# Shorter start-up for the fused reaction-diffusion and FFN kernel: wider first tiles, borrowed buffers, fewer DMAs, work spread over GpSimd and ScalarE

A Trainium2 kernel in raw Bass, reviewed for correctness before it was run.

## The reference

~~~python
import numpy as np
import jax
import jax.numpy as jnp
def _softmax(x, axis=-1):
    return jax.nn.softmax(x, axis=axis)
def _gelu(x):
    return jax.nn.gelu(x, approximate=True)
def _silu(x):
    return jax.nn.silu(x)
def _sigmoid(x):
    return jax.nn.sigmoid(x)
def _layernorm(x, axis=-1, eps=1e-05):
    m = jnp.mean(x, axis=axis, keepdims=True)
    v = jnp.var(x, axis=axis, keepdims=True)
    return (x - m) / jnp.sqrt(v + eps)
def _scatter_add(tgt, idx, src, axis=0):
    return tgt.at[idx].add(src)
def _segment_sum(src, seg, n):
    return jax.ops.segment_sum(src, seg, n)
kernel_name = 'mk_adaln_ffn_d1_seqx_r2_a35757'
def setup_inputs(seed: int=0):
    np.random.seed(seed)
    _w = jnp.asarray
    def _rec_inputs():
        import jax
        import jax.numpy as jnp
        _rk = jax.random.key(seed)
        x = 0.5 + 0.2887 * jax.random.normal(jax.random.fold_in(_rk, 1), (8, 1024, 512), jnp.float32)
        _lenS = 1024 - jax.random.randint(jax.random.fold_in(_rk, 7), (8,), 0, max(1, 1024 // 4) + 1, jnp.int32)
        _lenS2 = 1024 - jax.random.randint(jax.random.fold_in(_rk, 8), (8,), 0, max(1, 1024 // 4) + 1, jnp.int32)
        condB_zX = jax.random.uniform(jax.random.fold_in(_rk, 11), (8,), jnp.float32, 0.0, 0.983423)
        condB_zY = jax.random.uniform(jax.random.fold_in(_rk, 12), (8,), jnp.float32, 0.0, 0.979075)
        condB_zR = jax.random.uniform(jax.random.fold_in(_rk, 13), (8,), jnp.float32, 0.0, 0.9968)
        return (x, condB_zX, condB_zY, condB_zR)
    x, condB_zX, condB_zY, condB_zR = _rec_inputs()
    def _L0_cond_setup():
        import jax, jax.numpy as jnp
        import numpy as np
        key = jax.random.key(seed)
        k1, k2, k3, k4 = jax.random.split(key, 4)
        B, H, W = (64, 512, 512)
        return {'y': jax.random.uniform(k1, (B, H, W), dtype=jnp.float32), 'zX': jax.random.uniform(k2, (B, 1), dtype=jnp.float32), 'zY': jax.random.uniform(k3, (B, 1), dtype=jnp.float32), 'zR': jax.random.uniform(k4, (B, 1), dtype=jnp.float32), 'dx': 1, 'dy': 1}
    _L0_cond_all = _L0_cond_setup()
    _L0_cond_in = {k: v for k, v in _L0_cond_all.items() if k in ()}
    del _L0_cond_all
    def _L0_ffn_setup():
        import jax, jax.numpy as jnp
        import numpy as np
        LORA_DIM = 16
        LORA_TOKEN_INDEX = 1
        B, S, D, H = (4, 1024, 512, 2048)
        key = jax.random.key(seed)
        ks = jax.random.split(key, 6)
        x = jax.random.normal(ks[0], (B, S, D), dtype=jnp.float32)
        W1 = jax.random.normal(ks[1], (H, D), dtype=jnp.float32) * 0.02
        b1 = jnp.zeros((H,), dtype=jnp.float32)
        W2 = jax.random.normal(ks[2], (D, H), dtype=jnp.float32) * 0.02
        b2 = jnp.zeros((D,), dtype=jnp.float32)
        scale = jnp.asarray(0.001, dtype=jnp.float32)
        return {'x': x, 'W1': W1, 'b1': b1, 'W2': W2, 'b2': b2, 'scale': scale}
    _L0_ffn_all = _L0_ffn_setup()
    _L0_ffn_in = {k: v for k, v in _L0_ffn_all.items() if k in ('W1', 'b1', 'W2', 'b2', 'scale')}
    del _L0_ffn_all
    return {'x': x, 'condB_zX': condB_zX, 'condB_zY': condB_zY, 'condB_zR': condB_zR, 'L0_ffn_W1': _L0_ffn_in['W1'], 'L0_ffn_b1': _L0_ffn_in['b1'], 'L0_ffn_W2': _L0_ffn_in['W2'], 'L0_ffn_b2': _L0_ffn_in['b2'], 'L0_ffn_scale': _L0_ffn_in['scale']}
def reference(x, condB_zX, condB_zY, condB_zR, L0_ffn_W1, L0_ffn_b1, L0_ffn_W2, L0_ffn_b2, L0_ffn_scale):
    import jax
    import jax.numpy as jnp
    def _L0_cond_ref(y, zX, zY, zR, dx, dy):
        import jax, jax.numpy as jnp
        import numpy as np
        yp_x = jnp.pad(y, ((0, 0), (0, 0), (1, 1)), mode='reflect')
        lap_x = (yp_x[:, :, :-2] - 2.0 * y + yp_x[:, :, 2:]) / (dx * dx)
        yp_y = jnp.pad(y, ((0, 0), (1, 1), (0, 0)), mode='reflect')
        lap_y = (yp_y[:, :-2, :] - 2.0 * y + yp_y[:, 2:, :]) / (dy * dy)
        du_dt = zX[:, :, None] * lap_x + zY[:, :, None] * lap_y + zR[:, :, None] * y * (1.0 - y)
        return du_dt
    def _L0_ffn_ref(x, W1, b1, W2, b2, scale):
        import jax, jax.numpy as jnp
        import numpy as np
        LORA_DIM = 16
        LORA_TOKEN_INDEX = 1
        B, S, D, H = (4, 1024, 512, 2048)
        Bx, Sx, Dx = x.shape
        Hx = W1.shape[0]
        lt = jax.lax.dynamic_slice_in_dim(x, LORA_TOKEN_INDEX, LORA_DIM, axis=1)
        even = lt[:, ::2, :]
        odd = lt[:, 1::2, :]
        m1 = (even[:, :4, :, None] * odd[:, :4, None, :]).reshape(Bx, Hx, Dx)
        m2 = (even[:, 4:, :, None] * odd[:, 4:, None, :]).reshape(Bx, Dx, Hx)
        h = jnp.einsum('bsd,hd->bsh', x, W1) + scale * jnp.einsum('bsd,bhd->bsh', x, m1) + b1
        h = jax.nn.gelu(h, approximate=False)
        out = jnp.einsum('bsh,oh->bso', h, W2) + scale * jnp.einsum('bsh,boh->bso', h, m2) + b2
        return out
    x = x + _L0_ffn_ref(_L0_cond_ref(x, condB_zX[:, None], condB_zY[:, None], condB_zR[:, None], 1, 1), L0_ffn_W1, L0_ffn_b1, L0_ffn_W2, L0_ffn_b2, L0_ffn_scale)
    return x
_drawn_inputs = setup_inputs
def setup_inputs(seed=0):
    import zlib
    import numpy as np
    out = dict(_drawn_inputs(seed))
    spreads = {'L0_ffn_b1': (0.0, 0.1), 'L0_ffn_b2': (0.0, 0.1)}
    factors = {'condB_zR': 3.461}
    for name, (base, spread) in spreads.items():
        noise = np.random.default_rng([zlib.crc32(name.encode()), seed]).standard_normal(out[name].shape)
        drawn = base * np.exp(spread * noise) if base else spread * noise
        out[name] = jnp.asarray(drawn.astype(out[name].dtype))
    for name, factor in factors.items():
        out[name] = (out[name] * factor).astype(out[name].dtype)
    return out
~~~

## The kernel before

This version passed the check below.

~~~python
import concourse.bass as bass
from concourse import mybir
from contextlib import ExitStack
def adaln_ffn_kernel(nc: bass.Bass, xT, x, zX, zY, zR, w1, b1, w2, b2, scale, out):
    f32 = mybir.dt.float32
    f32r = mybir.dt.float32r
    ALU = mybir.AluOpType
    ACT = mybir.ActivationFunctionType
    B, S, D = 8, 1024, 512
    NH = 2 * B
    NK = 16
    G = NH * NK
    NP = 8
    NST = 3
    DRAM_EP = nc.dram_tensor("ep_scratch", (B * 8, D), f32, kind="Internal").ap()
    def w_step(n):
        b, k = divmod(n, NK)
        return k - 2 if b == 0 else 16 * (2 * b - 1) + 2 + int(1.75 * k)
    def p_step(m):
        H, n = divmod(m, NP)
        return -1 if H == 0 else 16 * (H - 1) + 1 + int(1.7 * n)
    def sc_step(b):
        return -1 if b == 0 else 16 * (2 * b - 2) + 6
    ctx = ExitStack()
    with ctx:
        def sb(name, shape, dt=f32):
            return ctx.enter_context(nc.sbuf_tensor(name, shape, dt))
        def sem(name):
            return ctx.enter_context(nc.semaphore(name))
        Wh = sb("Wh", [128, NK, 1024], f32r)
        Wl = sb("Wl", [128, NK, 1024], f32r)
        yh = sb("yh", [128, 2, 4, 512], f32r)
        yl = sb("yl", [128, 2, 4, 512], f32r)
        gh = sb("gh", [128, 2, 512], f32r)
        gl = sb("gl", [128, 2, 512], f32r)
        stg = sb("stg", [128, NST, 1024])
        EB = sb("EB", [128, 2, 1024])
        xr = sb("xr", [128, 4, 512])
        b2t = sb("b2t", [128, 512])
        X = sb("X", [128, 2, 6, 130])
        T = sb("T", [128, 2, 4, 64])
        XS = sb("XS", [128, 6, 18])
        SC = sb("SC", [128, 2, 4, 8])
        b1t = sb("b1t", [128, NK])
        zt = sb("zt", [128, 5, B])
        zn = sb("zn", [64, 6])
        po = [ctx.enter_context(nc.psum_tensor(f"po{t}", [128, 512], f32)) for t in range(4)]
        ph = [ctx.enter_context(nc.psum_tensor(f"ph{t}", [128, 512], f32)) for t in range(4)]
        s_l1 = sem("s_l1")
        s_l2 = sem("s_l2")
        s_o = sem("s_o")
        s_ge = sem("s_ge")
        s_gh = sem("s_gh")
        s_gl = sem("s_gl")
        s_st = sem("s_st")
        s_wh = sem("s_wh")
        s_wl = sem("s_wl")
        s_af = sem("s_af")
        s_y = sem("s_y")
        s_yh = sem("s_yh")
        s_yl = sem("s_yl")
        s_ev = sem("s_ev")
        s_xb = sem("s_xb")
        s_sc = sem("s_sc")
        s_v = sem("s_v")
        s_ep = sem("s_ep")
        d_c = sem("d_c")
        d_zn = sem("d_zn")
        d_b2 = sem("d_b2")
        d_N = sem("d_N")
        d_ep = sem("d_ep")
        d_xs = sem("d_xs")
        d_st = [sem(f"d_st{i}") for i in range(NST)]
        d_eb = [sem(f"d_eb{i}") for i in range(2)]
        d_X = [sem(f"d_X{i}") for i in range(2)]
        d_xr = [sem(f"d_xr{i}") for i in range(4)]
        d_out = [sem(f"d_out{i}") for i in range(4)]
        N = xr[0:64, 0:3, :]
        nW = xr[0:64, 3, :]
        nA = EB[0:64, 1, 0:512]
        nB = EB[0:64, 1, 512:1024]
        block = ctx.enter_context(nc.Block())
        queue = []
        def at(step, fn):
            queue.append((step, len(queue), fn))
        def rows(dst, b, t0, n, s):
            def src(p0, np_, d0, nd):
                return bass.AP(xT.tensor, (b * D + d0) * S + t0, [[4 * S, np_], [S, nd], [1, n]])
            return [(dst[1:127, :, :], src(1, 126, 3, 6)),
                    (dst[0:1, 1:6, :], src(0, 1, 0, 5)), (dst[0:1, 0:1, :], src(0, 1, 1, 1)),
                    (dst[127:128, 0:5, :], src(127, 1, 507, 5)), (dst[127:128, 5:6, :], src(127, 1, 510, 1))]
        def load_X(i):
            def fn(e):
                H, tile = divmod(i, 4)
                b, t0 = H // 2, (H % 2) * 512 + 128 * tile
                if i >= 2:
                    e.wait_ge(s_y, 2 * (i - 2) + 2)
                lo = 1 if t0 == 0 else 0
                hi = 129 if t0 + 128 == S else 130
                for dst, src in rows(X[:, i % 2, :, lo:hi], b, t0 - 1 + lo, hi - lo, None):
                    e.dma_start(dst, src).then_inc(d_X[i % 2], 16)
            at(-5 if i < 2 else p_step(2 * (i - 2) + 1) + 0.7, fn)
        def load_XS(b):
            def fn(e):
                if b:
                    e.wait_ge(s_sc, b)
                for dst, src in rows(XS[:, :, :], b, 0, 18, None):
                    e.dma_start(dst, src).then_inc(d_xs, 16)
            at(-8 if b == 0 else sc_step(b - 1) + 1.5, fn)
        def load_stg(n):
            def fn(e):
                k = n % NK
                if n >= NST:
                    e.wait_ge(s_wl, n - NST + 1)
                e.dma_start(stg[:, n % NST, 0:512], w1[k]).then_inc(d_st[n % NST], 16)
                e.dma_start(stg[:, n % NST, 512:1024], w2[k]).then_inc(d_st[n % NST], 16)
            at(-6 if n < NST else w_step(n - NST) + 2, fn)
        def load_EB(v):
            def fn(e):
                b, j = divmod(v, 4)
                if v == 0:
                    e.wait_ge(d_ep, 16)
                if v >= 2:
                    e.wait_ge(s_st, 4 * (v - 2) + 4)
                r = 8 * b
                e.dma_start(EB[:, v % 2, 0:512], DRAM_EP[r + j:r + j + 1, :].broadcast_to([128, 512]))\
                 .then_inc(d_eb[v % 2], 16)
                e.dma_start(EB[:, v % 2, 512:1024].rearrange("p (i q) -> p i q", i=4),
                            bass.AP(DRAM_EP.tensor, (r + 4) * D + j * 128, [[0, 128], [D, 4], [1, 128]]))\
                 .then_inc(d_eb[v % 2], 16)
            at(-3 if v < 2 else w_step(4 * (v - 2) + 3) + 1, fn)
        def load_xr(H):
            def fn(e):
                b, t0 = H // 2, (H % 2) * 512
                for t in range(4):
                    if H == 0:
                        e.wait_ge(d_ep, 16)
                    else:
                        e.wait_ge(d_out[t], 16 * H)
                    e.dma_start(xr[:, t, :], x[b, t0 + 128 * t:t0 + 128 * (t + 1), :]).then_inc(d_xr[t], 16)
            at(2 if H == 0 else 16 * H + 4, fn)
        def store(H):
            def fn(e):
                b, t0 = H // 2, (H % 2) * 512
                for t in range(4):
                    e.wait_ge(s_ev, 4 * H + t + 1)
                    e.dma_start(out[b, t0 + 128 * t:t0 + 128 * (t + 1), :], xr[:, t, :]).then_inc(d_out[t], 16)
            at(16 * (H + 1) + 1, fn)
        def load_first(e):
            for b in range(B):
                e.dma_start(N[8 * b:8 * b + 8, :, :].rearrange("p a d -> p (a d)"),
                            bass.AP(x.tensor, b * S * D, [[2 * D, 8], [1, 3 * D]])).then_inc(d_N, 16)
            for i, z in enumerate((zX, zY, zR)):
                e.dma_start(zn[:, i:i + 1], bass.AP(z.tensor, 0, [[1, 8], [0, 8], [1, 1]])).then_inc(d_zn, 16)
            e.dma_start(zn[:, 5:6], bass.AP(scale.tensor, 0, [[0, 64], [1, 1]])).then_inc(d_zn, 16)
            for i, z in enumerate((zX, zY, zR)):
                e.dma_start(zt[:, i, :], bass.AP(z.tensor, 0, [[0, 128], [1, 8]])).then_inc(d_c, 16)
            e.dma_start(b1t[:, :].rearrange("p (j c) -> p j c", j=4),
                        b1.rearrange("(j p c) -> p j c", j=4, c=4)).then_inc(d_c, 16)
            e.dma_start(b2t[:, :], bass.AP(b2.tensor, 0, [[0, 128], [1, 512]])).then_inc(d_b2, 16)
        at(-10, load_first)
        def store_ep(e):
            e.wait_ge(s_ep, 1)
            e.dma_start(DRAM_EP[:, :], N[:, 0, :]).then_inc(d_ep, 16)
        at(-4, store_ep)
        for i in range(4 * NH):
            load_X(i)
        for b in range(B):
            load_XS(b)
        for n in range(B * NK):
            load_stg(n)
        for v in range(4 * B):
            load_EB(v)
        for H in range(NH):
            load_xr(H)
            store(H)
        queue.sort(key=lambda q: q[:2])
        @block.sync
        def _(e):
            for _, _, fn in queue:
                fn(e)
            for t in range(4):
                e.wait_ge(d_out[t], 16 * NH)
        w_at, w_after, p_at, p_after, sc_at = {}, {}, {}, {}, {}
        for n in range(B * NK):
            if w_step(n) >= 0:
                w_at.setdefault(w_step(n), []).append(n)
            w_after.setdefault(max(w_step(n) + 1, 0), []).append(n)
        for m in range(NP, NP * NH):
            p_at.setdefault(p_step(m), []).append(m)
            p_after.setdefault(p_step(m) + 1, []).append(m)
        for b in range(1, B):
            sc_at.setdefault(sc_step(b), []).append(b)
        last = G + 1
        @block.gpsimd
        def _(e):
            e.wait_ge(d_b2, 16)
            for H in range(NH):
                for t in range(4):
                    e.wait_ge(d_xr[t], 16 * (H + 1))
                    e.tensor_tensor(xr[:, t, :], xr[:, t, :], b2t[:, :], ALU.add).then_inc(s_xb, 1)
        @block.tensor
        def _(e):
            def l1(g):
                H, k = divmod(g, NK)
                b, h = divmod(H, 2)
                if k == 0:
                    e.wait_ge(s_yl, NP * (H + 1))
                if h == 0:
                    e.wait_ge(s_wl, NK * b + k + 1)
                if g >= 4:
                    e.wait_ge(s_gl, g - 3)
                for c in range(4):
                    wc = slice(128 * c, 128 * c + 128)
                    e.matmul(ph[g % 4][:, :], Wh[:, k, wc], yh[:, h, c, :], start=(c == 0), stop=False)
                    e.matmul(ph[g % 4][:, :], Wh[:, k, wc], yl[:, h, c, :], start=False, stop=False)
                    mm = e.matmul(ph[g % 4][:, :], Wl[:, k, wc], yh[:, h, c, :], start=False, stop=(c == 3))
                mm.then_inc(s_l1, 1)
            def l2(g):
                H, k = divmod(g, NK)
                e.wait_ge(s_gl, g + 1)
                for t in range(4):
                    if k == 0 and H > 0:
                        e.wait_ge(s_ev, 4 * (H - 1) + t + 1)
                    st = slice(128 * t, 128 * t + 128)
                    e.matmul(po[t][:, :], gh[:, g % 2, st], Wh[:, k, 512:1024], start=(k == 0), stop=False)
                    e.matmul(po[t][:, :], gh[:, g % 2, st], Wl[:, k, 512:1024], start=False, stop=False)
                    mm = e.matmul(po[t][:, :], gl[:, g % 2, st], Wh[:, k, 512:1024], start=False, stop=(k == NK - 1))
                    if k == NK - 1:
                        mm.then_inc(s_o, 1)
                        if t == 3:
                            mm = None
                if mm is not None:
                    mm.then_inc(s_l2, 1)
            for g in range(G + 1):
                if g < G:
                    l1(g)
                if g > 0:
                    l2(g - 1)
        def l2_done(e, g):
            H, k = divmod(g, NK)
            if k == NK - 1:
                e.wait_ge(s_o, 4 * (H + 1))
            else:
                e.wait_ge(s_l2, (NK - 1) * H + k + 1)
        @block.scalar
        def _(e):
            def affine(m):
                H, n = divmod(m, NP)
                tile = 4 * H + n // 2
                e.wait_ge(d_X[tile % 2], 80 * (tile // 2 + 1))
                if m:
                    e.wait_ge(s_yl, m)
                o = 1 + 64 * (n % 2)
                e.activation(T[:, 0, :, :], X[:, tile % 2, 1:5, o:o + 64], ACT.Identity,
                             bias=zt[:, 4, H // 2:H // 2 + 1], scale=zt[:, 3, H // 2:H // 2 + 1]).then_inc(s_af, 1)
            def yhi(m):
                H, n = divmod(m, NP)
                e.wait_ge(s_y, m + 1)
                if n == 0 and H >= 2:
                    e.wait_ge(s_l1, NK * (H - 1))
                e.activation(yh[:, H % 2, :, 64 * n:64 * n + 64], T[:, 0, :, :], ACT.Copy).then_inc(s_yh, 1)
            def whi(n):
                b, k = divmod(n, NK)
                e.wait_ge(s_st, n + 1)
                if b:
                    l2_done(e, NK * (2 * b - 1) + k)
                e.activation(Wh[:, k, :], stg[:, n % NST, :], ACT.Copy).then_inc(s_wh, 1)
            e.wait_ge(d_c, 64)
            e.wait_ge(s_v, 4)
            for m in range(NP):
                affine(m)
                if m == 0:
                    whi(0)
                yhi(m)
            for g in range(last):
                if g < G:
                    e.wait_ge(s_l1, g + 1)
                    e.activation(ph[g % 4][:, :], ph[g % 4][:, :], ACT.Gelu,
                                 bias=b1t[:, g % NK:g % NK + 1]).then_inc(s_ge, 1)
                    e.wait_ge(s_ge, g + 1)
                    if g >= 2:
                        l2_done(e, g - 2)
                    e.activation(gh[:, g % 2, :], ph[g % 4][:, :], ACT.Copy).then_inc(s_gh, 1)
                for n in w_after.get(g, []):
                    if n:
                        whi(n)
                for m in p_after.get(g, []):
                    yhi(m)
                for m in p_at.get(g, []):
                    affine(m)
        @block.vector
        def _(e):
            links = [0]
            def link(ins):
                links[0] += 1
                ins.then_inc(s_v, 1)
            def linked():
                e.wait_ge(s_v, links[0])
            def fold(n):
                b, k = divmod(n, NK)
                j, c = divmod(k, 4)
                v = 4 * b + j
                e.wait_ge(d_st[n % NST], 32 * (n // NST + 1))
                if c == 0:
                    e.wait_ge(d_eb[v % 2], 32 * (v // 2 + 1))
                if k == 0:
                    e.wait_ge(s_sc, b + 1)
                for cd in range(4):
                    sl = slice(128 * cd, 128 * cd + 128)
                    e.scalar_tensor_tensor(stg[:, n % NST, sl], EB[:, v % 2, 128 * c:128 * c + 128],
                                           SC[:, b % 2, cd, j:j + 1], stg[:, n % NST, sl], ALU.mult, ALU.add)
                for i in range(4):
                    sl = slice(512 + 128 * i, 640 + 128 * i)
                    op = e.scalar_tensor_tensor(stg[:, n % NST, sl], EB[:, v % 2, sl],
                                                SC[:, b % 2, c, 4 + i:5 + i], stg[:, n % NST, sl], ALU.mult, ALU.add)
                op.then_inc(s_st, 1)
            def wlo(n):
                e.wait_ge(s_wh, n + 1)
                k = n % NK
                e.tensor_tensor(Wl[:, k, :], stg[:, n % NST, :], Wh[:, k, :].bitcast(f32), ALU.subtract)\
                 .then_inc(s_wl, 1)
            def piece(m):
                H, n = divmod(m, NP)
                b, h = divmod(H, 2)
                tile = 4 * H + n // 2
                x_ = X[:, tile % 2, :, :]
                e.wait_ge(d_X[tile % 2], 80 * (tile // 2 + 1))
                if h == 0 and n == 0:
                    link(e.tensor_copy(x_[:, :, 0:1], x_[:, :, 2:3]))
                if h == 1 and n == 6:
                    link(e.tensor_copy(x_[:, :, 129:130], x_[:, :, 127:128]))
                o = 1 + 64 * (n % 2)
                if m:
                    e.wait_ge(s_y, m)
                link(e.tensor_tensor(T[:, 1, :, :], x_[:, 0:4, o:o + 64], x_[:, 2:6, o:o + 64], ALU.add))
                e.wait_ge(s_af, m + 1)
                link(e.tensor_tensor(T[:, 0, :, :], T[:, 0, :, :], x_[:, 1:5, o:o + 64], ALU.mult))
                linked()
                link(e.scalar_tensor_tensor(T[:, 0, :, :], T[:, 1, :, :], zt[:, 0, b:b + 1], T[:, 0, :, :],
                                            ALU.mult, ALU.add))
                linked()
                link(e.tensor_tensor(T[:, 1, :, :], x_[:, 1:5, o - 1:o + 63], x_[:, 1:5, o + 1:o + 65], ALU.add))
                linked()
                e.scalar_tensor_tensor(T[:, 0, :, :], T[:, 1, :, :], zt[:, 1, b:b + 1], T[:, 0, :, :],
                                       ALU.mult, ALU.add).then_inc(s_y, 1)
            def ylo(m):
                H, n = divmod(m, NP)
                e.wait_ge(s_yh, m + 1)
                sl = slice(64 * n, 64 * n + 64)
                e.tensor_tensor(yl[:, H % 2, :, sl], T[:, 0, :, :], yh[:, H % 2, :, sl].bitcast(f32), ALU.subtract)\
                 .then_inc(s_yl, 1)
            def scalars(b):
                e.wait_ge(d_xs, 80 * (b + 1))
                if b >= 2:
                    e.wait_ge(s_st, NK * (b - 1))
                cen = XS[:, 1:5, 2:17:2]
                o = SC[:, b % 2, :, :]
                tb = T[:, 1, :, 0:8]
                link(e.tensor_scalar(o, cen, zt[:, 3, b:b + 1], zt[:, 4, b:b + 1], ALU.mult, ALU.add))
                link(e.tensor_tensor(tb, XS[:, 0:4, 2:17:2], XS[:, 2:6, 2:17:2], ALU.add))
                linked()
                link(e.tensor_tensor(o, o, cen, ALU.mult))
                linked()
                link(e.scalar_tensor_tensor(o, tb, zt[:, 0, b:b + 1], o, ALU.mult, ALU.add))
                linked()
                link(e.tensor_tensor(tb, XS[:, 1:5, 1:16:2], XS[:, 1:5, 3:18:2], ALU.add))
                linked()
                e.scalar_tensor_tensor(o, tb, zt[:, 1, b:b + 1], o, ALU.mult, ALU.add).then_inc(s_sc, 1)
                e.wait_ge(s_sc, b + 1)
            def glo(g):
                e.wait_ge(s_gh, g + 1)
                e.tensor_tensor(gl[:, g % 2, :], ph[g % 4][:, :], gh[:, g % 2, :].bitcast(f32), ALU.subtract)\
                 .then_inc(s_gl, 1)
            def evac(H):
                for t in range(4):
                    e.wait_ge(s_o, 4 * H + t + 1)
                    e.wait_ge(s_xb, 4 * H + t + 1)
                    e.tensor_tensor(xr[:, t, :], po[t][:, :], xr[:, t, :], ALU.add).then_inc(s_ev, 1)
            def coefficients(z, w):
                link(e.tensor_scalar(z[3], z[2], -1.0, None, ALU.mult))
                link(e.tensor_tensor(z[4], z[0], z[1], ALU.add))
                linked()
                link(e.tensor_scalar(z[4], z[4], -2.0, None, ALU.mult))
                linked()
                link(e.tensor_tensor(z[4], z[4], z[2], ALU.add))
                linked()
            e.wait_ge(d_c, 64)
            coefficients([zt[:, i, :] for i in range(5)], B)
            e.wait_ge(d_zn, 64)
            coefficients([zn[:, i:i + 1] for i in range(5)], 1)
            e.wait_ge(d_N, 16 * B)
            link(e.tensor_tensor(nA, N[:, 0, :], N[:, 2, :], ALU.add))
            link(e.tensor_tensor(nB[:, 1:511], N[:, 1, 0:510], N[:, 1, 2:512], ALU.add))
            link(e.tensor_scalar(nB[:, 0:1], N[:, 1, 1:2], 2.0, None, ALU.mult))
            link(e.tensor_scalar(nB[:, 511:512], N[:, 1, 510:511], 2.0, None, ALU.mult))
            link(e.tensor_scalar(nW, N[:, 1, :], zn[:, 3:4], zn[:, 4:5], ALU.mult, ALU.add))
            linked()
            link(e.tensor_tensor(nW, nW, N[:, 1, :], ALU.mult))
            linked()
            link(e.scalar_tensor_tensor(nW, nB, zn[:, 0:1], nW, ALU.mult, ALU.add))
            linked()
            link(e.scalar_tensor_tensor(nW, nA, zn[:, 1:2], nW, ALU.mult, ALU.add))
            linked()
            e.tensor_scalar(N[:, 0, :].rearrange("p (c q) -> p c q", c=4),
                            nW.rearrange("p (q c) -> p c q", c=4), zn[:, 5:6], None, ALU.mult).then_inc(s_ep, 1)
            scalars(0)
            piece(0)
            fold(0)
            ylo(0)
            wlo(0)
            for m in range(1, NP):
                piece(m)
                ylo(m)
            fold(1)
            for g in range(last):
                if g < G:
                    glo(g)
                if g % NK == 0 and g > 0:
                    evac(g // NK - 1)
                for n in w_after.get(g, []):
                    if n:
                        wlo(n)
                for m in p_after.get(g, []):
                    ylo(m)
                for b in sc_at.get(g, []):
                    scalars(b)
                for n in w_at.get(g, []):
                    fold(n)
                for m in p_at.get(g, []):
                    piece(m)
_INS = ["xT", "x", "zX", "zY", "zR", "w1", "b1", "w2", "b2", "scale"]
def kernel(x, condB_zX, condB_zY, condB_zR, L0_ffn_W1, L0_ffn_b1, L0_ffn_W2, L0_ffn_b2, L0_ffn_scale):
    import numpy as _np
    import concourse.bacc as _bacc
    from concourse import mybir as _mybir
    from concourse.bass_utils import run_bass_kernel_spmd as _run
    x = _np.asarray(x)
    w1 = _np.asarray(L0_ffn_W1).reshape(4, 128, 4, 128, 4).transpose(0, 2, 3, 4, 1).reshape(16, 128, 512)
    w2 = _np.asarray(L0_ffn_W2).reshape(512, 4, 128, 4).transpose(1, 3, 2, 0).reshape(16, 128, 512)
    data = {
        "xT": x.transpose(0, 2, 1), "x": x, "zX": condB_zX, "zY": condB_zY, "zR": condB_zR,
        "w1": w1, "b1": L0_ffn_b1, "w2": w2, "b2": L0_ffn_b2, "scale": _np.asarray(L0_ffn_scale).reshape(1),
    }
    nc = _bacc.Bacc("TRN2", target_bir_lowering=False, num_devices=1)
    arrays, args = {}, []
    for name in _INS:
        a = _np.ascontiguousarray(data[name])
        arrays[f"in_{name}_dram"] = a
        args.append(nc.dram_tensor(f"in_{name}_dram", a.shape, _mybir.dt.from_np(a.dtype), kind="ExternalInput").ap())
    args.append(nc.dram_tensor("out_0_dram", (8, 1024, 512), _mybir.dt.float32, kind="ExternalOutput").ap())
    adaln_ffn_kernel(nc, *args)
    r = _run(nc, [arrays], core_ids=[0])
    return r.results[0]["out_0_dram"]
~~~

## The change

The change shortens the prologue before the first matmul. The first half is computed as four 128-token tiles instead of eight 64-token pieces. GpSimd does the neighbour sums and ScalarE the affine term. Idle buffers (`T`, `b2t`, `stg`, `xr`) serve as tile temporaries until their real use begins. Each tile of `x` now takes three DMAs instead of five, the three condition vectors are stacked into one input, the first weight loads move to the ScalarE queue, and a dummy Gelu brings in the activation table early.

~~~diff
--- before.py
+++ after.py
@@ -1,8 +1,8 @@
 import concourse.bass as bass
 from concourse import mybir
 from contextlib import ExitStack
-def adaln_ffn_kernel(nc: bass.Bass, xT, x, zX, zY, zR, w1, b1, w2, b2, scale, out):
+def adaln_ffn_kernel(nc: bass.Bass, xT, x, z, w1, b1, w2, b2, scale, out):
     f32 = mybir.dt.float32
     f32r = mybir.dt.float32r
     ALU = mybir.AluOpType
     ACT = mybir.ActivationFunctionType
@@ -14,9 +14,9 @@
     NST = 3
     DRAM_EP = nc.dram_tensor("ep_scratch", (B * 8, D), f32, kind="Internal").ap()
     def w_step(n):
         b, k = divmod(n, NK)
-        return k - 2 if b == 0 else 16 * (2 * b - 1) + 2 + int(1.75 * k)
+        return k - 3 if b == 0 else 16 * (2 * b - 1) + 2 + int(1.75 * k)
     def p_step(m):
         H, n = divmod(m, NP)
         return -1 if H == 0 else 16 * (H - 1) + 1 + int(1.7 * n)
     def sc_step(b):
@@ -41,8 +41,10 @@
         T = sb("T", [128, 2, 4, 64])
         XS = sb("XS", [128, 6, 18])
         SC = sb("SC", [128, 2, 4, 8])
         b1t = sb("b1t", [128, NK])
+        scr = sb("scr", [128, 4, 8])
+        junk = sb("junk", [128, 1])
         zt = sb("zt", [128, 5, B])
         zn = sb("zn", [64, 6])
         po = [ctx.enter_context(nc.psum_tensor(f"po{t}", [128, 512], f32)) for t in range(4)]
         ph = [ctx.enter_context(nc.psum_tensor(f"ph{t}", [128, 512], f32)) for t in range(4)]
@@ -63,8 +65,12 @@
         s_xb = sem("s_xb")
         s_sc = sem("s_sc")
         s_v = sem("s_v")
         s_ep = sem("s_ep")
+        s_na = sem("s_na")
+        s_nw = sem("s_nw")
+        s_ab = sem("s_ab")
+        d_b1 = sem("d_b1")
         d_c = sem("d_c")
         d_zn = sem("d_zn")
         d_b2 = sem("d_b2")
         d_N = sem("d_N")
@@ -78,44 +84,55 @@
         N = xr[0:64, 0:3, :]
         nW = xr[0:64, 3, :]
         nA = EB[0:64, 1, 0:512]
         nB = EB[0:64, 1, 512:1024]
+        def first_tile(i):
+            t4 = lambda a: a.rearrange("p (c s) -> p c s", c=4)
+            if i in (0, 2):
+                t = (T[:, :, :, :].rearrange("p a c s -> p (a c s)"), stg[:, 2, 0:512], stg[:, 2, 512:1024])
+            elif i == 1:
+                t = (b2t[:, :], stg[:, 1, 0:512], stg[:, 1, 512:1024])
+            else:
+                t = (xr[:, 0, :], xr[:, 1, :], xr[:, 2, :])
+            return X[:, i % 2, :, :], [t4(a) for a in t]
         block = ctx.enter_context(nc.Block())
         queue = []
         def at(step, fn):
             queue.append((step, len(queue), fn))
-        def rows(dst, b, t0, n, s):
-            def src(p0, np_, d0, nd):
-                return bass.AP(xT.tensor, (b * D + d0) * S + t0, [[4 * S, np_], [S, nd], [1, n]])
-            return [(dst[1:127, :, :], src(1, 126, 3, 6)),
-                    (dst[0:1, 1:6, :], src(0, 1, 0, 5)), (dst[0:1, 0:1, :], src(0, 1, 1, 1)),
-                    (dst[127:128, 0:5, :], src(127, 1, 507, 5)), (dst[127:128, 5:6, :], src(127, 1, 510, 1))]
+        def rows(dst, b, t0, n):
+            def src(d0, *dims):
+                return bass.AP(xT.tensor, (b * D + d0) * S + t0, [*dims, [1, n]])
+            return [(dst[:, 1:5, :], src(0, [4 * S, 128], [S, 4])),
+                    (dst[1:127, 0:6:5, :], src(3, [4 * S, 126], [5 * S, 2])),
+                    (dst[0:128:127, 0:6:5, :], src(1, [506 * S, 2], [3 * S, 2]))]
         def load_X(i):
             def fn(e):
                 H, tile = divmod(i, 4)
                 b, t0 = H // 2, (H % 2) * 512 + 128 * tile
                 if i >= 2:
                     e.wait_ge(s_y, 2 * (i - 2) + 2)
                 lo = 1 if t0 == 0 else 0
                 hi = 129 if t0 + 128 == S else 130
-                for dst, src in rows(X[:, i % 2, :, lo:hi], b, t0 - 1 + lo, hi - lo, None):
+                for dst, src in rows(X[:, i % 2, :, lo:hi], b, t0 - 1 + lo, hi - lo):
                     e.dma_start(dst, src).then_inc(d_X[i % 2], 16)
-            at(-5 if i < 2 else p_step(2 * (i - 2) + 1) + 0.7, fn)
+            at([-9, -8.5, -6, -5][i] if i < 4 else max(p_step(2 * (i - 2) + 1) + 0.7, 1), fn)
         def load_XS(b):
             def fn(e):
-                if b:
+                if b > 1:
                     e.wait_ge(s_sc, b)
-                for dst, src in rows(XS[:, :, :], b, 0, 18, None):
+                for dst, src in rows(XS[:, :, :], b, 0, 18):
                     e.dma_start(dst, src).then_inc(d_xs, 16)
-            at(-8 if b == 0 else sc_step(b - 1) + 1.5, fn)
+            at(1.5 if b == 1 else sc_step(b - 1) + 1.5, fn)
         def load_stg(n):
             def fn(e):
                 k = n % NK
                 if n >= NST:
                     e.wait_ge(s_wl, n - NST + 1)
+                elif n:
+                    e.wait_ge(s_y, 2 * n + 2 if n == 2 else 4)
                 e.dma_start(stg[:, n % NST, 0:512], w1[k]).then_inc(d_st[n % NST], 16)
                 e.dma_start(stg[:, n % NST, 512:1024], w2[k]).then_inc(d_st[n % NST], 16)
-            at(-6 if n < NST else w_step(n - NST) + 2, fn)
+            at([None, -5.5, -4.5][n] if n < NST else w_step(n - NST) + 2, fn)
         def load_EB(v):
             def fn(e):
                 b, j = divmod(v, 4)
                 if v == 0:
@@ -127,15 +144,15 @@
                  .then_inc(d_eb[v % 2], 16)
                 e.dma_start(EB[:, v % 2, 512:1024].rearrange("p (i q) -> p i q", i=4),
                             bass.AP(DRAM_EP.tensor, (r + 4) * D + j * 128, [[0, 128], [D, 4], [1, 128]]))\
                  .then_inc(d_eb[v % 2], 16)
-            at(-3 if v < 2 else w_step(4 * (v - 2) + 3) + 1, fn)
+            at(-7 if v < 2 else w_step(4 * (v - 2) + 3) + 1, fn)
         def load_xr(H):
             def fn(e):
                 b, t0 = H // 2, (H % 2) * 512
                 for t in range(4):
                     if H == 0:
-                        e.wait_ge(d_ep, 16)
+                        e.wait_ge(s_y, 8)
                     else:
                         e.wait_ge(d_out[t], 16 * H)
                     e.dma_start(xr[:, t, :], x[b, t0 + 128 * t:t0 + 128 * (t + 1), :]).then_inc(d_xr[t], 16)
             at(2 if H == 0 else 16 * H + 4, fn)
@@ -146,29 +163,26 @@
                     e.wait_ge(s_ev, 4 * H + t + 1)
                     e.dma_start(out[b, t0 + 128 * t:t0 + 128 * (t + 1), :], xr[:, t, :]).then_inc(d_out[t], 16)
             at(16 * (H + 1) + 1, fn)
         def load_first(e):
-            for b in range(B):
-                e.dma_start(N[8 * b:8 * b + 8, :, :].rearrange("p a d -> p (a d)"),
-                            bass.AP(x.tensor, b * S * D, [[2 * D, 8], [1, 3 * D]])).then_inc(d_N, 16)
-            for i, z in enumerate((zX, zY, zR)):
-                e.dma_start(zn[:, i:i + 1], bass.AP(z.tensor, 0, [[1, 8], [0, 8], [1, 1]])).then_inc(d_zn, 16)
+            e.dma_start(zt[:, 0:3, :], bass.AP(z.tensor, 0, [[0, 128], [8, 3], [1, 8]])).then_inc(d_c, 16)
+            e.dma_start(N, bass.AP(x.tensor, 0, [[S * D, 8], [2 * D, 8], [D, 3], [1, D]])).then_inc(d_N, 16)
+            e.dma_start(zn[:, 0:3], bass.AP(z.tensor, 0, [[1, 8], [0, 8], [8, 3]])).then_inc(d_zn, 16)
             e.dma_start(zn[:, 5:6], bass.AP(scale.tensor, 0, [[0, 64], [1, 1]])).then_inc(d_zn, 16)
-            for i, z in enumerate((zX, zY, zR)):
-                e.dma_start(zt[:, i, :], bass.AP(z.tensor, 0, [[0, 128], [1, 8]])).then_inc(d_c, 16)
-            e.dma_start(b1t[:, :].rearrange("p (j c) -> p j c", j=4),
-                        b1.rearrange("(j p c) -> p j c", j=4, c=4)).then_inc(d_c, 16)
+        at(-10, load_first)
+        def load_b2(e):
+            e.wait_ge(s_y, 4)
             e.dma_start(b2t[:, :], bass.AP(b2.tensor, 0, [[0, 128], [1, 512]])).then_inc(d_b2, 16)
-        at(-10, load_first)
+        at(-3.5, load_b2)
         def store_ep(e):
             e.wait_ge(s_ep, 1)
             e.dma_start(DRAM_EP[:, :], N[:, 0, :]).then_inc(d_ep, 16)
-        at(-4, store_ep)
+        at(-8, store_ep)
         for i in range(4 * NH):
             load_X(i)
-        for b in range(B):
+        for b in range(1, B):
             load_XS(b)
-        for n in range(B * NK):
+        for n in range(1, B * NK):
             load_stg(n)
         for v in range(4 * B):
             load_EB(v)
         for H in range(NH):
@@ -193,8 +207,22 @@
             sc_at.setdefault(sc_step(b), []).append(b)
         last = G + 1
         @block.gpsimd
         def _(e):
+            e.wait_ge(d_N, 16)
+            e.tensor_tensor(nA, N[:, 0, :], N[:, 2, :], ALU.add).then_inc(s_na, 1)
+            for i in range(4):
+                x_, (_, tb, ta) = first_tile(i)
+                e.wait_ge(d_X[i % 2], 48 * (i // 2 + 1))
+                if i == 2:
+                    e.wait_ge(s_y, 2)
+                if i == 3:
+                    e.wait_ge(d_ep, 16)
+                if i == 0:
+                    e.tensor_copy(x_[:, :, 0:1], x_[:, :, 2:3]).then_inc(s_ab, 1)
+                    e.wait_ge(s_ab, 1)
+                e.tensor_tensor(tb, x_[:, 0:4, 1:129], x_[:, 2:6, 1:129], ALU.add).then_inc(s_ab, 1)
+                e.tensor_tensor(ta, x_[:, 1:5, 0:128], x_[:, 1:5, 2:130], ALU.add).then_inc(s_ab, 1)
             e.wait_ge(d_b2, 16)
             for H in range(NH):
                 for t in range(4):
                     e.wait_ge(d_xr[t], 16 * (H + 1))
@@ -247,9 +275,9 @@
         def _(e):
             def affine(m):
                 H, n = divmod(m, NP)
                 tile = 4 * H + n // 2
-                e.wait_ge(d_X[tile % 2], 80 * (tile // 2 + 1))
+                e.wait_ge(d_X[tile % 2], 48 * (tile // 2 + 1))
                 if m:
                     e.wait_ge(s_yl, m)
                 o = 1 + 64 * (n % 2)
                 e.activation(T[:, 0, :, :], X[:, tile % 2, 1:5, o:o + 64], ACT.Identity,
@@ -265,15 +293,37 @@
                 e.wait_ge(s_st, n + 1)
                 if b:
                     l2_done(e, NK * (2 * b - 1) + k)
                 e.activation(Wh[:, k, :], stg[:, n % NST, :], ACT.Copy).then_inc(s_wh, 1)
-            e.wait_ge(d_c, 64)
-            e.wait_ge(s_v, 4)
-            for m in range(NP):
-                affine(m)
-                if m == 0:
+            e.dma_start(stg[:, 0, 0:512], w1[0]).then_inc(d_st[0], 16)
+            e.dma_start(stg[:, 0, 512:1024], w2[0]).then_inc(d_st[0], 16)
+            e.dma_start(b1t[:, :].rearrange("p (j c) -> p j c", j=4),
+                        b1.rearrange("(j p c) -> p j c", j=4, c=4)).then_inc(d_b1, 16)
+            e.wait_ge(d_c, 16)
+            e.activation(junk[:, :], zt[:, 0, 0:1], ACT.Gelu)
+            e.wait_ge(d_N, 16)
+            e.wait_ge(s_v, 8)
+            e.activation(nW, N[:, 1, :], ACT.Identity, bias=zn[:, 4:5], scale=zn[:, 3:4]).then_inc(s_nw, 1)
+            def first_affine(i):
+                x_, (t0, _, _) = first_tile(i)
+                e.wait_ge(d_X[i % 2], 48 * (i // 2 + 1))
+                if i == 2:
+                    e.wait_ge(s_yl, 2)
+                if i == 3:
+                    e.wait_ge(d_ep, 16)
+                e.activation(t0, x_[:, 1:5, 1:129], ACT.Identity,
+                             bias=zt[:, 4, 0:1], scale=zt[:, 3, 0:1]).then_inc(s_af, 2)
+            first_affine(0)
+            first_affine(1)
+            for i in range(4):
+                e.wait_ge(s_y, 2 * i + 2)
+                e.activation(yh[:, 0, :, 128 * i:128 * i + 128], first_tile(i)[1][0], ACT.Copy).then_inc(s_yh, 2)
+                if i < 2:
+                    first_affine(i + 2)
+                if i == 2:
                     whi(0)
-                yhi(m)
+            whi(1)
+            e.wait_ge(d_b1, 16)
             for g in range(last):
                 if g < G:
                     e.wait_ge(s_l1, g + 1)
                     e.activation(ph[g % 4][:, :], ph[g % 4][:, :], ACT.Gelu,
@@ -282,9 +332,9 @@
                     if g >= 2:
                         l2_done(e, g - 2)
                     e.activation(gh[:, g % 2, :], ph[g % 4][:, :], ACT.Copy).then_inc(s_gh, 1)
                 for n in w_after.get(g, []):
-                    if n:
+                    if n > 1:
                         whi(n)
                 for m in p_after.get(g, []):
                     yhi(m)
                 for m in p_at.get(g, []):
@@ -324,9 +374,9 @@
                 H, n = divmod(m, NP)
                 b, h = divmod(H, 2)
                 tile = 4 * H + n // 2
                 x_ = X[:, tile % 2, :, :]
-                e.wait_ge(d_X[tile % 2], 80 * (tile // 2 + 1))
+                e.wait_ge(d_X[tile % 2], 48 * (tile // 2 + 1))
                 if h == 0 and n == 0:
                     link(e.tensor_copy(x_[:, :, 0:1], x_[:, :, 2:3]))
                 if h == 1 and n == 6:
                     link(e.tensor_copy(x_[:, :, 129:130], x_[:, :, 127:128]))
@@ -350,22 +400,24 @@
                 sl = slice(64 * n, 64 * n + 64)
                 e.tensor_tensor(yl[:, H % 2, :, sl], T[:, 0, :, :], yh[:, H % 2, :, sl].bitcast(f32), ALU.subtract)\
                  .then_inc(s_yl, 1)
             def scalars(b):
-                e.wait_ge(d_xs, 80 * (b + 1))
+                if b:
+                    e.wait_ge(d_xs, 48 * b)
                 if b >= 2:
                     e.wait_ge(s_st, NK * (b - 1))
-                cen = XS[:, 1:5, 2:17:2]
+                x_ = XS[:, :, :] if b else X[:, 0, :, 1:19]
+                cen = x_[:, 1:5, 2:17:2]
                 o = SC[:, b % 2, :, :]
-                tb = T[:, 1, :, 0:8]
+                tb = scr[:, :, :]
                 link(e.tensor_scalar(o, cen, zt[:, 3, b:b + 1], zt[:, 4, b:b + 1], ALU.mult, ALU.add))
-                link(e.tensor_tensor(tb, XS[:, 0:4, 2:17:2], XS[:, 2:6, 2:17:2], ALU.add))
+                link(e.tensor_tensor(tb, x_[:, 0:4, 2:17:2], x_[:, 2:6, 2:17:2], ALU.add))
                 linked()
                 link(e.tensor_tensor(o, o, cen, ALU.mult))
                 linked()
                 link(e.scalar_tensor_tensor(o, tb, zt[:, 0, b:b + 1], o, ALU.mult, ALU.add))
                 linked()
-                link(e.tensor_tensor(tb, XS[:, 1:5, 1:16:2], XS[:, 1:5, 3:18:2], ALU.add))
+                link(e.tensor_tensor(tb, x_[:, 1:5, 1:16:2], x_[:, 1:5, 3:18:2], ALU.add))
                 linked()
                 e.scalar_tensor_tensor(o, tb, zt[:, 1, b:b + 1], o, ALU.mult, ALU.add).then_inc(s_sc, 1)
                 e.wait_ge(s_sc, b + 1)
             def glo(g):
@@ -384,43 +436,63 @@
                 link(e.tensor_scalar(z[4], z[4], -2.0, None, ALU.mult))
                 linked()
                 link(e.tensor_tensor(z[4], z[4], z[2], ALU.add))
                 linked()
-            e.wait_ge(d_c, 64)
+            e.wait_ge(d_c, 16)
             coefficients([zt[:, i, :] for i in range(5)], B)
-            e.wait_ge(d_zn, 64)
+            e.wait_ge(d_zn, 32)
             coefficients([zn[:, i:i + 1] for i in range(5)], 1)
-            e.wait_ge(d_N, 16 * B)
-            link(e.tensor_tensor(nA, N[:, 0, :], N[:, 2, :], ALU.add))
+            e.wait_ge(d_N, 16)
             link(e.tensor_tensor(nB[:, 1:511], N[:, 1, 0:510], N[:, 1, 2:512], ALU.add))
             link(e.tensor_scalar(nB[:, 0:1], N[:, 1, 1:2], 2.0, None, ALU.mult))
             link(e.tensor_scalar(nB[:, 511:512], N[:, 1, 510:511], 2.0, None, ALU.mult))
-            link(e.tensor_scalar(nW, N[:, 1, :], zn[:, 3:4], zn[:, 4:5], ALU.mult, ALU.add))
-            linked()
+            e.wait_ge(s_nw, 1)
             link(e.tensor_tensor(nW, nW, N[:, 1, :], ALU.mult))
             linked()
             link(e.scalar_tensor_tensor(nW, nB, zn[:, 0:1], nW, ALU.mult, ALU.add))
             linked()
+            e.wait_ge(s_na, 1)
             link(e.scalar_tensor_tensor(nW, nA, zn[:, 1:2], nW, ALU.mult, ALU.add))
             linked()
             e.tensor_scalar(N[:, 0, :].rearrange("p (c q) -> p c q", c=4),
                             nW.rearrange("p (q c) -> p c q", c=4), zn[:, 5:6], None, ALU.mult).then_inc(s_ep, 1)
+            def first_stencil(i):
+                x_, (t0, tb, ta) = first_tile(i)
+                e.wait_ge(s_af, 2 * i + 2)
+                link(e.tensor_tensor(t0, t0, x_[:, 1:5, 1:129], ALU.mult))
+                linked()
+                e.wait_ge(s_ab, 2 * i + 2)
+                link(e.scalar_tensor_tensor(t0, tb, zt[:, 0, 0:1], t0, ALU.mult, ALU.add))
+                linked()
+                e.wait_ge(s_ab, 2 * i + 3)
+                e.scalar_tensor_tensor(t0, ta, zt[:, 1, 0:1], t0, ALU.mult, ALU.add).then_inc(s_y, 2)
+            def first_lo(i):
+                sl = slice(128 * i, 128 * i + 128)
+                e.wait_ge(s_yh, 2 * i + 2)
+                e.tensor_tensor(yl[:, 0, :, sl], first_tile(i)[1][0], yh[:, 0, :, sl].bitcast(f32),
+                                ALU.subtract).then_inc(s_yl, 2)
+            e.wait_ge(d_X[0], 48)
             scalars(0)
-            piece(0)
+            first_stencil(0)
+            first_stencil(1)
+            first_lo(0)
+            first_stencil(2)
+            first_lo(1)
             fold(0)
-            ylo(0)
+            first_stencil(3)
+            first_lo(2)
             wlo(0)
-            for m in range(1, NP):
-                piece(m)
-                ylo(m)
+            first_lo(3)
             fold(1)
+            fold(2)
+            wlo(1)
             for g in range(last):
                 if g < G:
                     glo(g)
                 if g % NK == 0 and g > 0:
                     evac(g // NK - 1)
                 for n in w_after.get(g, []):
-                    if n:
+                    if n > 1:
                         wlo(n)
                 for m in p_after.get(g, []):
                     ylo(m)
                 for b in sc_at.get(g, []):
@@ -428,9 +500,9 @@
                 for n in w_at.get(g, []):
                     fold(n)
                 for m in p_at.get(g, []):
                     piece(m)
-_INS = ["xT", "x", "zX", "zY", "zR", "w1", "b1", "w2", "b2", "scale"]
+_INS = ["xT", "x", "z", "w1", "b1", "w2", "b2", "scale"]
 def kernel(x, condB_zX, condB_zY, condB_zR, L0_ffn_W1, L0_ffn_b1, L0_ffn_W2, L0_ffn_b2, L0_ffn_scale):
     import numpy as _np
     import concourse.bacc as _bacc
     from concourse import mybir as _mybir
@@ -438,9 +510,9 @@
     x = _np.asarray(x)
     w1 = _np.asarray(L0_ffn_W1).reshape(4, 128, 4, 128, 4).transpose(0, 2, 3, 4, 1).reshape(16, 128, 512)
     w2 = _np.asarray(L0_ffn_W2).reshape(512, 4, 128, 4).transpose(1, 3, 2, 0).reshape(16, 128, 512)
     data = {
-        "xT": x.transpose(0, 2, 1), "x": x, "zX": condB_zX, "zY": condB_zY, "zR": condB_zR,
+        "xT": x.transpose(0, 2, 1), "x": x, "z": _np.stack([condB_zX, condB_zY, condB_zR]),
         "w1": w1, "b1": L0_ffn_b1, "w2": w2, "b2": L0_ffn_b2, "scale": _np.asarray(L0_ffn_scale).reshape(1),
     }
     nc = _bacc.Bacc("TRN2", target_bir_lowering=False, num_devices=1)
     arrays, args = {}, []
~~~

## The check

The check is the build for the chip, then a run in the instruction-level simulator with its race detector on. The run must end, and the outputs must be finite and agree with the reference within bounds. The ways it can end:

A. it passes
B. a data race: two accesses to the same memory (SBUF, PSUM or DRAM) that nothing orders, a PSUM bank conflict among them
C. a semaphore race: a wait that different increments can meet, or an increment or clear that is not ordered with a wait and can change what the wait sees
D. deadlock or hang: instructions wait on each other for ever, whether the build finds the cycle, the simulator stops, or the run times out
E. NaN or inf turns up in an output or on the way
F. wrong values: finite, but they differ from the reference by more than the check allows
G. a read of memory that was never written or still holds another tile's data, or an access out of bounds
H. the build refuses the kernel: no space, an operand or instruction that the hardware rules do not allow, or a check of the builder such as low-precision accumulation
I. the chip stops the program with an error

## The review, before the run

The riskiest part is the set of borrowed buffers. Each later DMA into one of them must follow the last reader of the temporary.

**`stg[:, 1]` and `stg[:, 2]` (`tb`, `ta`).** The last reader is the final op of `first_stencil`, which raises `s_y`. `load_stg(1)` waits for 4 and `load_stg(2)` for 6. GpSimd reuses `stg[:, 2]` for tile 2 after `s_y >= 2`. Safe.

**`T` (`t0` of tiles 0 and 2).** `first_affine(2)` waits for `s_yl >= 2`, which follows both readers of tile 0. `affine(8)` waits for `s_yl >= 8`. Safe.

**`xr[:, 0..2]` (tile 3).** Both tile-3 writers, GpSimd and `first_affine(3)`, wait for `d_ep`, so the readers of `N` are finished. `load_xr(0)` itself waits only for `s_y >= 8`, which does not cover `first_lo(3)`. However, the sync queue has already passed `load_stg(4)` to `load_stg(6)`. Their `s_wl` waits are met by `wlo` ops that follow `first_lo(3)` on VectorE. Safe through queue order.

**`b2t` (`t0` of tile 1).** This place deserves the least trust. After `first_stencil(1)` sets `s_y` to 4, `b2t` has two more readers:
- ScalarE's `yh[:, 0, :, 128 * i:128 * i + 128]` copy for `i = 1`;
- VectorE's `first_lo(1)`, which subtracts `yh` from `first_tile(1)[1][0]`.

`load_b2` overwrites the buffer after `e.wait_ge(s_y, 4)`. That count marks the end of the stencil, not of the hi/lo split.

Queue order does not rescue it. Before step -3.5 the sync engine has waited for `s_ep`, `d_ep` and `s_y` at 2, 4, 4 and 6. The 6 comes from `first_stencil(2)`. VectorE runs `first_stencil(2)` and only then `first_lo(1)`. ScalarE issues `first_affine(2)`, which stencil 2 needs, before the tile-1 copy.

So `s_y = 6` implies only `s_yl >= 2`; it implies neither `s_yh >= 4` nor `s_yl >= 4`. The first wait in the queue that would cover the readers is `s_wl >= 1` in `load_stg(3)` at step -1, after `load_b2`. A DMA write and two engine reads of `b2t` are therefore unordered. DMA latency may hide this in the values, but a detector that follows semaphores should report it. Waiting for `s_yl >= 4` would close it.

**Counts.**
- `d_X`: three DMAs give 48 per tile, and the waits use `48 * (...)`.
- `d_N` 16, `d_zn` 32, `d_c` 16, `d_b1` 16: each matches its DMAs.
- `s_v` is 8 after both `coefficients` calls.
- `s_ab` runs 3, 5, 7, 9, and the waits `2i+2` and `2i+3` name `tb` and `ta`.
- `s_af`, `s_y`, `s_yh` and `s_yl` step by 2 and reach 8, where the per-piece code resumes.
- `d_xs` is `48 * b` with batch 0 skipped.

**Deadlock.** `whi(0)` needs `fold(0)`, which needs only `d_st[0]`, `d_eb[0]` and `s_sc`. `first_lo(3)` needs the ScalarE copy after `whi(0)`. `wlo(1)` follows `fold(2)`, whose load needs `s_y >= 6`. `wlo(2)` and `fold(3)` run at `g = 0`. No cycle found.

**Indices.** The reflected rows are right: partition 0 takes d = 1 and 4, partition 127 takes 507 and 510. `scalars(0)` reads `X[:, 0, :, 1:19]`, which is tokens 0 to 17, before tile 2 replaces them. It avoids column 0, which GpSimd fills.

**`EB` scratch.** `nA` and `nB` are consumed before `s_ep`, and `load_EB(1)` follows `d_ep`. Safe.

**Build.** The `zn[:, 0:3]` load has a source whose last dim steps by 8, and `dst[0:128:127, ...]` steps partitions in dim 0 of a DMA. The SBUF page's one-row rule for dim 0 binds compute engines, so a refusal is possible but not expected.

**Numerics.** The arithmetic is the same stencil and hi/lo split. `junk` is never read and `scr` is written before it is read.

Chances: A 13%, B 68%, C 3%, D 3%, E 1%, F 2%, G 2%, H 7%, I 1%.

Forecast: B

## The result

The version was refused by the build.

~~~text
ValueError: Your last dimension for in_z_dram ap.ap=[[1, 8], [0, 8], [8, 3]] isn't contiguous! This results in O(n) DMAs for 1 element each. Fix or silence with `dma_start(..., allow_slow_non_contiguous=True)` or `with nc.allow_non_contiguous_dma(reason=...)`, which add [1, 1] padding
  line 524, in kernel: adaln_ffn_kernel(nc, *args)
  line 192, in adaln_ffn_kernel: @block.sync
  line 195, in _: fn(e)
  line 169, in load_first: e.dma_start(zn[:, 0:3], bass.AP(z.tensor, 0, [[1, 8], [0, 8], [8, 3]])).then_inc(d_zn, 16)
~~~

## The repair

A later version passed the same check. Against the failing version:

~~~diff
--- before.py
+++ after.py
@@ -44,7 +44,8 @@
         b1t = sb("b1t", [128, NK])
         scr = sb("scr", [128, 4, 8])
         junk = sb("junk", [128, 1])
-        zt = sb("zt", [128, 5, B])
+        zt = sb("zt", [128, B, 3])
+        zc = sb("zc", [128, 2, B])
         zn = sb("zn", [64, 6])
         po = [ctx.enter_context(nc.psum_tensor(f"po{t}", [128, 512], f32)) for t in range(4)]
         ph = [ctx.enter_context(nc.psum_tensor(f"ph{t}", [128, 512], f32)) for t in range(4)]
@@ -128,7 +129,7 @@
                 if n >= NST:
                     e.wait_ge(s_wl, n - NST + 1)
                 elif n:
-                    e.wait_ge(s_y, 2 * n + 2 if n == 2 else 4)
+                    e.wait_ge(s_y, 2 * n + 2)
                 e.dma_start(stg[:, n % NST, 0:512], w1[k]).then_inc(d_st[n % NST], 16)
                 e.dma_start(stg[:, n % NST, 512:1024], w2[k]).then_inc(d_st[n % NST], 16)
             at([None, -5.5, -4.5][n] if n < NST else w_step(n - NST) + 2, fn)
@@ -151,7 +152,7 @@
                 b, t0 = H // 2, (H % 2) * 512
                 for t in range(4):
                     if H == 0:
-                        e.wait_ge(s_y, 8)
+                        e.wait_ge(s_yl, 8)
                     else:
                         e.wait_ge(d_out[t], 16 * H)
                     e.dma_start(xr[:, t, :], x[b, t0 + 128 * t:t0 + 128 * (t + 1), :]).then_inc(d_xr[t], 16)
@@ -164,13 +165,13 @@
                     e.dma_start(out[b, t0 + 128 * t:t0 + 128 * (t + 1), :], xr[:, t, :]).then_inc(d_out[t], 16)
             at(16 * (H + 1) + 1, fn)
         def load_first(e):
-            e.dma_start(zt[:, 0:3, :], bass.AP(z.tensor, 0, [[0, 128], [8, 3], [1, 8]])).then_inc(d_c, 16)
+            e.dma_start(zt[:, :, :].rearrange("p b i -> p (b i)"), bass.AP(z.tensor, 0, [[0, 128], [1, 24]])).then_inc(d_c, 16)
             e.dma_start(N, bass.AP(x.tensor, 0, [[S * D, 8], [2 * D, 8], [D, 3], [1, D]])).then_inc(d_N, 16)
-            e.dma_start(zn[:, 0:3], bass.AP(z.tensor, 0, [[1, 8], [0, 8], [8, 3]])).then_inc(d_zn, 16)
+            e.dma_start(zn[:, 0:3], bass.AP(z.tensor, 0, [[3, 8], [0, 8], [1, 3]])).then_inc(d_zn, 16)
             e.dma_start(zn[:, 5:6], bass.AP(scale.tensor, 0, [[0, 64], [1, 1]])).then_inc(d_zn, 16)
         at(-10, load_first)
         def load_b2(e):
-            e.wait_ge(s_y, 4)
+            e.wait_ge(s_yl, 4)
             e.dma_start(b2t[:, :], bass.AP(b2.tensor, 0, [[0, 128], [1, 512]])).then_inc(d_b2, 16)
         at(-3.5, load_b2)
         def store_ep(e):
@@ -281,7 +282,7 @@
                     e.wait_ge(s_yl, m)
                 o = 1 + 64 * (n % 2)
                 e.activation(T[:, 0, :, :], X[:, tile % 2, 1:5, o:o + 64], ACT.Identity,
-                             bias=zt[:, 4, H // 2:H // 2 + 1], scale=zt[:, 3, H // 2:H // 2 + 1]).then_inc(s_af, 1)
+                             bias=zc[:, 1, H // 2:H // 2 + 1], scale=zc[:, 0, H // 2:H // 2 + 1]).then_inc(s_af, 1)
             def yhi(m):
                 H, n = divmod(m, NP)
                 e.wait_ge(s_y, m + 1)
@@ -311,7 +312,7 @@
                 if i == 3:
                     e.wait_ge(d_ep, 16)
                 e.activation(t0, x_[:, 1:5, 1:129], ACT.Identity,
-                             bias=zt[:, 4, 0:1], scale=zt[:, 3, 0:1]).then_inc(s_af, 2)
+                             bias=zc[:, 1, 0:1], scale=zc[:, 0, 0:1]).then_inc(s_af, 2)
             first_affine(0)
             first_affine(1)
             for i in range(4):
@@ -387,12 +388,12 @@
                 e.wait_ge(s_af, m + 1)
                 link(e.tensor_tensor(T[:, 0, :, :], T[:, 0, :, :], x_[:, 1:5, o:o + 64], ALU.mult))
                 linked()
-                link(e.scalar_tensor_tensor(T[:, 0, :, :], T[:, 1, :, :], zt[:, 0, b:b + 1], T[:, 0, :, :],
+                link(e.scalar_tensor_tensor(T[:, 0, :, :], T[:, 1, :, :], zt[:, b, 0:1], T[:, 0, :, :],
                                             ALU.mult, ALU.add))
                 linked()
                 link(e.tensor_tensor(T[:, 1, :, :], x_[:, 1:5, o - 1:o + 63], x_[:, 1:5, o + 1:o + 65], ALU.add))
                 linked()
-                e.scalar_tensor_tensor(T[:, 0, :, :], T[:, 1, :, :], zt[:, 1, b:b + 1], T[:, 0, :, :],
+                e.scalar_tensor_tensor(T[:, 0, :, :], T[:, 1, :, :], zt[:, b, 1:2], T[:, 0, :, :],
                                        ALU.mult, ALU.add).then_inc(s_y, 1)
             def ylo(m):
                 H, n = divmod(m, NP)
@@ -409,16 +410,16 @@
                 cen = x_[:, 1:5, 2:17:2]
                 o = SC[:, b % 2, :, :]
                 tb = scr[:, :, :]
-                link(e.tensor_scalar(o, cen, zt[:, 3, b:b + 1], zt[:, 4, b:b + 1], ALU.mult, ALU.add))
+                link(e.tensor_scalar(o, cen, zc[:, 0, b:b + 1], zc[:, 1, b:b + 1], ALU.mult, ALU.add))
                 link(e.tensor_tensor(tb, x_[:, 0:4, 2:17:2], x_[:, 2:6, 2:17:2], ALU.add))
                 linked()
                 link(e.tensor_tensor(o, o, cen, ALU.mult))
                 linked()
-                link(e.scalar_tensor_tensor(o, tb, zt[:, 0, b:b + 1], o, ALU.mult, ALU.add))
+                link(e.scalar_tensor_tensor(o, tb, zt[:, b, 0:1], o, ALU.mult, ALU.add))
                 linked()
                 link(e.tensor_tensor(tb, x_[:, 1:5, 1:16:2], x_[:, 1:5, 3:18:2], ALU.add))
                 linked()
-                e.scalar_tensor_tensor(o, tb, zt[:, 1, b:b + 1], o, ALU.mult, ALU.add).then_inc(s_sc, 1)
+                e.scalar_tensor_tensor(o, tb, zt[:, b, 1:2], o, ALU.mult, ALU.add).then_inc(s_sc, 1)
                 e.wait_ge(s_sc, b + 1)
             def glo(g):
                 e.wait_ge(s_gh, g + 1)
@@ -429,7 +430,7 @@
                     e.wait_ge(s_o, 4 * H + t + 1)
                     e.wait_ge(s_xb, 4 * H + t + 1)
                     e.tensor_tensor(xr[:, t, :], po[t][:, :], xr[:, t, :], ALU.add).then_inc(s_ev, 1)
-            def coefficients(z, w):
+            def coefficients(z):
                 link(e.tensor_scalar(z[3], z[2], -1.0, None, ALU.mult))
                 link(e.tensor_tensor(z[4], z[0], z[1], ALU.add))
                 linked()
@@ -438,9 +439,9 @@
                 link(e.tensor_tensor(z[4], z[4], z[2], ALU.add))
                 linked()
             e.wait_ge(d_c, 16)
-            coefficients([zt[:, i, :] for i in range(5)], B)
+            coefficients([zt[:, :, 0], zt[:, :, 1], zt[:, :, 2], zc[:, 0, :], zc[:, 1, :]])
             e.wait_ge(d_zn, 32)
-            coefficients([zn[:, i:i + 1] for i in range(5)], 1)
+            coefficients([zn[:, i:i + 1] for i in range(5)])
             e.wait_ge(d_N, 16)
             link(e.tensor_tensor(nB[:, 1:511], N[:, 1, 0:510], N[:, 1, 2:512], ALU.add))
             link(e.tensor_scalar(nB[:, 0:1], N[:, 1, 1:2], 2.0, None, ALU.mult))
@@ -464,7 +465,7 @@
                 link(e.scalar_tensor_tensor(t0, tb, zt[:, 0, 0:1], t0, ALU.mult, ALU.add))
                 linked()
                 e.wait_ge(s_ab, 2 * i + 3)
-                e.scalar_tensor_tensor(t0, ta, zt[:, 1, 0:1], t0, ALU.mult, ALU.add).then_inc(s_y, 2)
+                e.scalar_tensor_tensor(t0, ta, zt[:, 0, 1:2], t0, ALU.mult, ALU.add).then_inc(s_y, 2)
             def first_lo(i):
                 sl = slice(128 * i, 128 * i + 128)
                 e.wait_ge(s_yh, 2 * i + 2)
@@ -511,7 +512,7 @@
     w1 = _np.asarray(L0_ffn_W1).reshape(4, 128, 4, 128, 4).transpose(0, 2, 3, 4, 1).reshape(16, 128, 512)
     w2 = _np.asarray(L0_ffn_W2).reshape(512, 4, 128, 4).transpose(1, 3, 2, 0).reshape(16, 128, 512)
     data = {
-        "xT": x.transpose(0, 2, 1), "x": x, "z": _np.stack([condB_zX, condB_zY, condB_zR]),
+        "xT": x.transpose(0, 2, 1), "x": x, "z": _np.stack([condB_zX, condB_zY, condB_zR], axis=1),
         "w1": w1, "b1": L0_ffn_b1, "w2": w2, "b2": L0_ffn_b2, "scale": _np.asarray(L0_ffn_scale).reshape(1),
     }
     nc = _bacc.Bacc("TRN2", target_bir_lowering=False, num_devices=1)
~~~

## Which parts matter

Each of these was run through the same check:

- only the part of the repair at lines 47 to 131 (from `zt = sb("zt", [128, 5, B])`) of the failing version: was refused by the build ("AssertionError: in_.size() = 3072, out.size() = 1152 in_.shape = (128, 3, 8), out.shape = (128, 3, 3) /   line 525, in kernel: adaln_ffn_kernel(nc, *args) /   line 193, in adaln_ffn_kernel: @block.sync")
- only the part of the repair at lines 154 to 173 (from `e.wait_ge(s_y, 8)`) of the failing version: was refused by the build ("AssertionError: in_.size() = 3072, out.size() = 5120 in_.shape = (128, 24), out.shape = (128, 40) /   line 524, in kernel: adaln_ffn_kernel(nc, *args) /   line 192, in adaln_ffn_kernel: @block.sync")
- only the part of the repair at lines 417 to 432 (from `link(e.scalar_tensor_tensor(o, tb, zt[:, 0, b:b + 1], o, ALU.mult, ALU`) of the failing version: was refused by the build, as before
- the repair without its part at lines 154 to 173 (from `e.wait_ge(s_y, 8)`) of the failing version: was refused by the build ("AssertionError: in_.size() = 3072, out.size() = 1152 in_.shape = (128, 3, 8), out.shape = (128, 3, 3) /   line 525, in kernel: adaln_ffn_kernel(nc, *args) /   line 193, in adaln_ffn_kernel: @block.sync")
- the repair without its part at lines 284 to 390 (from `bias=zt[:, 4, H // 2:H // 2 + 1], scale=zt[:, 3, H // 2:H // 2 + 1]).t`) of the failing version: was refused by the build ("IndexError: slice (Some(3), Some(4), None) for dimension 2 is out of range [0, 3] for [128, 8, 3] /   line 525, in kernel: adaln_ffn_kernel(nc, *args) /   line 275, in adaln_ffn_kernel: @block.scalar")
- the repair without its part at lines 395 to 412 (from `e.scalar_tensor_tensor(T[:, 0, :, :], T[:, 1, :, :], zt[:, 1, b:b + 1]`) of the failing version: was refused by the build ("IndexError: slice (Some(3), Some(4), None) for dimension 2 is out of range [0, 3] for [128, 8, 3] /   line 525, in kernel: adaln_ffn_kernel(nc, *args) /   line 343, in adaln_ffn_kernel: @block.vector")

## Why

The fault is one line of `load_first`:

`e.dma_start(zn[:, 0:3], bass.AP(z.tensor, 0, [[1, 8], [0, 8], [8, 3]])).then_inc(d_zn, 16)`

The wrapper builds `z` as `_np.stack([condB_zX, condB_zY, condB_zR])`, a 3 by 8 array. The three values of one batch therefore lie 8 elements apart. `zn` wants those three side by side on each partition, so the source pattern ends in `[8, 3]`: three elements with step 8.

Unless the check is silenced, the builder requires the last dimension of this DRAM pattern to be contiguous, and it raises the error with `ap.ap=[[1, 8], [0, 8], [8, 3]]`. The version before loaded one column at a time with `[[1, 8], [0, 8], [1, 1]]`. That pattern also moves single elements, but it passed. Merging three loads into one removed that form.

`load_first` is queued at step -10, first in the sync queue. Its first two DMAs were accepted and the third raised. The build stopped there, so nothing was simulated.

The repair stacks with `axis=1`, so `z` is 8 by 3 and one batch's three values are adjacent. The `zn` source becomes `[[3, 8], [0, 8], [1, 3]]`. Partition 8b+j then reads elements 3b, 3b+1 and 3b+2. This cures the cause; it does not merely silence the check.

The other layout edits follow from it:
- With the 8 by 3 array, the old `zt[:, 0:3, :]` load would itself need a strided last dimension. `zt` is therefore held as `[128, B, 3]` and filled by one `[1, 24]` run.
- The derived coefficients move to `zc`, and the uses of `zt` take the batch index first.

The runs of parts show that these pieces belong together. With only lines 47 to 131, the old `zt` load meets a `(128, 3, 3)` destination with a `(128, 3, 8)` source. With only lines 154 to 173, 24 source values meet 40 destination values. Leaving out either of the two blocks of index changes that were tried this way (lines 284 to 390, lines 395 to 412) gives an `IndexError` at the slice 3 to 4, where a batch index still addresses a dimension of size 3. Lines 417 to 432 alone fail as before.

Some lines have nothing to do with the message. `2 * n + 2` gives the same 4 and 6 as the expression it replaces, and dropping `w` from `coefficients` is cosmetic. The waits changed from `s_y` to `s_yl` in `load_b2` and `load_xr` cannot affect this refusal, which is raised earlier in the sync queue.

The `load_b2` change does order the DMA into `b2t` after `first_lo(1)`, which the code otherwise leaves unordered. Whether the race detector would have reported that is not settled. Both `s_yl` waits sit in the same part as the `z` loads, and no run separates them.

A smaller repair would be to put back one-column loads from the stacked array, with source offset `8 * i` and pattern `[[1, 8], [0, 8], [1, 1]]`, and to wait for 64 on `d_zn` (not run). Passing `allow_slow_non_contiguous=True` would at best only silence the check (not run). The one-column loads could still meet the `b2t` race.

## On a chip

By what is shown, this line would cost time on a chip and not correctness: the Trainium skill's DMA page says a strided last dimension lowers to one descriptor per element, here 64 times 3, or 192, far below its limit of 65,535 per engine. The builder's message also calls it slow and offers a way to silence it, so the one objection shown is the builder's; the line was not run on a chip, where the unordered `load_b2` would be a separate hazard.

## The review in hindsight

The review saw the line and let it go: "The `zn[:, 0:3]` load has a source whose last dim steps by 8" ended in "a refusal is possible but not expected", at 7% for H. The step that went wrong was treating the builder as lenient. It answered with the rule on partition steps in dim 0, which concerns `dst[0:128:127, ...]` and says nothing about a strided last dimension.

Two things pointed to the refusal before any run. The replaced loads ended in `[1, 1]`, one column per DMA, and the change turned exactly that into `[8, 3]`. The DMA page's rules also tell the author to rearrange so that the last dimension is contiguous.

The build comes before the race detector, so a doubtful operand had to be settled before the race could count as the first failure. The `b2t` finding holds up by reading: before step -3.5 the sync queue waits on nothing later than `s_y` at 6, which does not cover `first_lo(1)`. The repair moves that wait to `s_yl`. No run shows the detector reporting it.

## What to carry to other kernels

When several small DMAs are merged into one, read the last pair of each new access pattern: a step other than 1 with a count above 1 was refused by the build here, though the single-element loads it replaced had passed. Cure it by arranging the host array so that the values wanted side by side are adjacent, then carry the new layout through every load and index, since each half-converted version that was run failed to build. When forecasting the first failure, settle the build's rules before weighing races, because the detector never sees a kernel that does not build.
